# A change to a kernel

A Trainium2 kernel in Tile for eight cores. Each change is traced through the code before it is run; then its result is given, and at the end why.

## The inputs

From the reference program:

~~~python
kernel_name = 'mk_prb_d1_jaxref_r4_faa65b'
~~~

The reference program's inputs, by name, type and shape, before any split over the cores:

~~~text
L0_attn_x: bfloat16 [16, 512, 256]
L0_attn_Wq: bfloat16 [512, 256]
L0_attn_Wkv_down: bfloat16 [64, 256]
L0_attn_Wk_up: bfloat16 [512, 64]
L0_attn_Wv_up: bfloat16 [512, 64]
L0_attn_Wo: bfloat16 [256, 512]
L0_ffn_w_gate: bfloat16 [704, 256]
L0_ffn_w_up: bfloat16 [704, 256]
L0_ffn_w_down: bfloat16 [256, 704]
~~~

## The kernel

This version passes the check below.

~~~python
import concourse.bass as bass
from concourse import mybir
from concourse.kernels.custom_comms.mesh import tile_mesh_allgather_device
from concourse.libnrt import PhysicalAddress, get_dma_mask_from_physical, logical_to_physical_core_id
F32 = mybir.dt.float32
F16 = mybir.dt.float16
BF = mybir.dt.bfloat16
I32 = mybir.dt.int32
U16 = mybir.dt.uint16
A = mybir.AluOpType
AF = mybir.ActivationFunctionType
X = mybir.AxisListType.X
ALL = ("core_a", "core_b", "hbm")
GROUPS = [list(range(8))]
NT = 8
NH = 16
LEAD = 3
MAGIC = 1.5 * 2.0**22
NORM_ON_ACT = range(0, NH, 2)
def input_shard_spec():
    return {
        "L0_attn_x": (ALL, None, None),
        "L0_ffn_w_gate": (("core_a", "core_b"), "hbm"),
        "L0_ffn_w_up": (("core_a", "core_b"), "hbm"),
        "L0_ffn_w_down": (ALL, None),
    }
def gather_on_rank0(tc, cc, recv, out, mine):
    for arm in tc.SwitchCoreId([mybir.EngineType.Pool]):
        me = arm.logical % 8
        phys = [logical_to_physical_core_id(arm.logical - me + r, arm.node_id_4, trn_type="TRN2") for r in range(8)]
        masks = [get_dma_mask_from_physical(p, phys[0]) for p in phys]
        to = PhysicalAddress.from_phys(phys[0])
        cc.remote_dma(out[:, me], mine, remote_sem=recv, pid=to.pnc, routing_id=to.rid, dma_engine_mask=masks[me])
        if me == 0:
            cc.wait_inc(recv, sum(m.bit_count() for m in masks), acquire=[out])
def v16(ap):
    return ap.rearrange("p (b j) -> p b j", j=16)
def ajb(ap):
    return ap.rearrange("p (a j b) -> p a j b", a=4, j=16)
def bc(ap):
    return ap.rearrange("p (a b) -> p a b", a=4)[:, :, None, :].to_broadcast([128, 4, 16, 11])
def fp4_grid(nc, pool, P, F, y, y3, out, scale_bc, tag):
    e = pool.tile([P, F], F32, name="e_" + tag, bufs=2 if tag == "x" else 1)
    nc.vector.tensor_scalar(e[:].bitcast(I32), y.bitcast(I32), 0x7F800000, None, A.bitwise_and)
    nc.vector.tensor_scalar(e[:], e[:], 1.0, MAGIC, A.max, A.mult)
    nc.gpsimd.tensor_tensor(y, y, e[:], A.add)
    nc.gpsimd.tensor_tensor(y, y, e[:], A.subtract)
    nc.gpsimd.tensor_tensor(out, y3, scale_bc, A.mult)
def kernel(tc, ins, outs):
    nc = tc.nc
    out = outs[0]
    x = ins["L0_attn_x"]
    with (
        tc.sbuf_pool(name="const", bufs=1) as cp,
        tc.sbuf_pool(name="work", bufs=2) as wp,
        tc.sbuf_pool(name="pexp", bufs=3) as ep,
        tc.psum_pool(name="psA", bufs=2) as pA,
        tc.psum_pool(name="psB", bufs=3) as pB,
        tc.psum_pool(name="psC", bufs=3) as pC,
        tc.manual_schedule(engines={mybir.EngineType.PE}),
    ):
        xb = cp.tile([128, NT, 256], BF, name="xb")
        xf = x[:, :, :].rearrange("b (t p) d -> p (b t) d", p=128)
        nc.sync.dma_start(out=xb[:, 0:2, :], in_=xf[:, 0:2, :])
        nc.scalar.dma_start(out=xb[:, 2:4, :], in_=xf[:, 2:4, :])
        wkv = cp.tile([64, 256], BF, name="wkv")
        nc.scalar.dma_start(out=wkv[:], in_=ins["L0_attn_Wkv_down"][:, :])
        wk = cp.tile([128, 4, 64], BF, name="wk")
        nc.scalar.dma_start(out=wk[:], in_=ins["L0_attn_Wk_up"][:, :].rearrange("(k p) m -> p k m", p=128))
        wq = cp.tile([128, 4, 256], BF, name="wq")
        nc.scalar.dma_start(out=wq[:], in_=ins["L0_attn_Wq"][:, :].rearrange("(k p) m -> p k m", p=128))
        for i in range(2, 4):
            nc.sync.dma_start(out=xb[:, 2 * i : 2 * i + 2, :], in_=xf[:, 2 * i : 2 * i + 2, :])
        wgu = cp.tile([88, 4, 128], BF, name="wgu")
        nc.sync.dma_start(out=wgu[:, 0:2, :], in_=ins["L0_ffn_w_gate"][:, :].rearrange("(h p) c -> p h c", p=88))
        nc.sync.dma_start(out=wgu[:, 2:4, :], in_=ins["L0_ffn_w_up"][:, :].rearrange("(h p) c -> p h c", p=88))
        wd = cp.tile([32, 704], BF, name="wd")
        nc.sync.dma_start(out=wd[:], in_=ins["L0_ffn_w_down"][:, :])
        wv = cp.tile([128, 4, 64], BF, name="wv")
        nc.sync.dma_start(out=wv[:], in_=ins["L0_attn_Wv_up"][:, :].rearrange("(k p) m -> p k m", p=128))
        wo = cp.tile([128, 2, 512], BF, name="wo")
        nc.sync.dma_start(out=wo[:], in_=ins["L0_attn_Wo"][:, :].rearrange("(k p) m -> p k m", p=128))
        warm = cp.tile([128, 512], BF, name="warm")
        nc.vector.memset(warm[:], 0.0)
        mhalf = cp.tile([128, 4], F32, name="mhalf")
        nc.vector.memset(mhalf[:], -0.5)
        idf = cp.tile([128, 128], F32, name="idf")
        nc.gpsimd.memset(idf[:], 0.0)
        nc.gpsimd.affine_select(
            out=idf[:], in_=idf[:], compare_op=A.not_equal, fill=1.0, base=0,
            pattern=[[-1, 128]], channel_multiplier=1,
        )
        idh = cp.tile([128, 128], F16, name="idh")
        nc.vector.tensor_copy(idh[:], idf[:])
        idb = cp.tile([128, 128], BF, name="idb")
        nc.vector.tensor_copy(idb[:], idf[:])
        LT = [cp.tile([128, 1024], F16, name=f"LT{i}") for i in range(2)]
        QA = [cp.tile([128, 8, 512], F16, name=f"QA{i}") for i in range(2)]
        LR = [slice(0, 64), slice(64, 128)]
        ZR = [slice(64, 128), slice(0, 64)]
        OR = [slice(64, 65), slice(0, 1)]
        for i in range(2):
            eng = (nc.vector, nc.gpsimd)[i]
            eng.memset(LT[i][ZR[i], :], 0.0)
            eng.memset(LT[i][OR[i], :], -1.0)
            for g in (0, 4):
                eng.memset(QA[i][ZR[i], g : g + 4, :], 0.0)
        Ln = cp.tile([128, NT, 65], F16, name="Ln")
        nc.gpsimd.memset(Ln[:, :, 64:65], 1.0)
        def warm_up(n):
            for _ in range(n):
                pwm = pB.tile([128, 512], F32, name="pwm", tag="B")
                nc.tensor.matmul(pwm[:], warm[:, 0:128], warm[:], start=True, stop=True)
        st = cp.tile([128, NT, 6], F32, name="st")
        mv = cp.tile([128, NT, 2], F32, name="mv")
        rstd = cp.tile([128, NT], F32, name="rstd")
        nmean = cp.tile([128, NT], F32, name="nmean")
        xn = cp.tile([128, NT, 256], F16, name="xn")
        xn32 = cp.tile([128, NT, 256], F32, name="xn32")
        xnT = cp.tile([128, 2, 1024], F16, name="xnT")
        def layernorm(hb):
            ts = range(4 * hb, 4 * hb + 4)
            sl = slice(4 * hb, 4 * hb + 4)
            sl = slice(4 * hb, 4 * hb + 4)
            for t in ts:
                nc.vector.bn_stats(st[:, t, :], xb[:, t, :])
                nc.vector.bn_aggr(mv[:, t, :], st[:, t, :])
            nc.vector.tensor_scalar(rstd[:, sl], mv[:, sl, 1], 1e-5, None, A.add)
            nc.gpsimd.tensor_tensor(rstd[:, sl], rstd[:, sl], mhalf[:], A.pow)
            nc.vector.scalar_tensor_tensor(nmean[:, sl], mv[:, sl, 0], -1.0, rstd[:, sl], A.mult, A.mult)
            for t in ts:
                nc.vector.tensor_scalar(xn[:, t, :], xb[:, t, :], mv[:, t, 0:1], rstd[:, t : t + 1], A.subtract, A.mult)
        def xn_transpose(hb):
            ts = range(4 * hb, 4 * hb + 4)
            for k in range(2):
                pt = pC.tile([128, 4, 128], F16, name="pt", tag="C")
                for t in ts:
                    nc.tensor.transpose(pt[:, t - 4 * hb, :], xn[:, t, k * 128 : k * 128 + 128], idh[:])
                nc.scalar.copy(xnT[:, k, hb * 512 : hb * 512 + 512], pt[:].rearrange("p a b -> p (a b)"))
        wkvT = cp.tile([128, 2, 128], F16, name="wkvT")
        Mw = cp.tile([128, 2, 4, 128], F16, name="Mw")
        def weights_qk():
            pw = pC.tile([128, 2, 64], BF, name="pw", tag="C")
            for k in range(2):
                nc.tensor.transpose(pw[:, k, :], wkv[:, k * 128 : k * 128 + 128], idb[0:64, 0:64])
            nc.scalar.copy(wkvT[:, :, 0:64], pw[:])
            nc.scalar.copy(wkvT[:, :, 64:128], pw[:])
            for par in range(2):
                pm = pA.tile([128, 2, 4, 64], F32, name="pm", tag="A")
                for mt in range(2):
                    for pr in range(4):
                        nc.tensor.matmul(
                            pm[:, mt, pr, :],
                            wq[64 * par : 64 * par + 64, pr, mt * 128 : mt * 128 + 128],
                            wk[64 * par : 64 * par + 64, pr, :],
                            start=True, stop=True,
                        )
                nc.scalar.mul(Mw[:, :, :, 64 * par : 64 * par + 64], pm[:], 0.125)
        def latents(b):
            tk = slice(b * 512, b * 512 + 512)
            pl = pA.tile([128, 512], F32, name="pl", tag="A")
            for k in range(2):
                nc.tensor.matmul(pl[:], wkvT[:, k, :], xnT[:, k, tk], start=(k == 0), stop=(k == 1))
            nc.vector.tensor_copy(LT[0][0:64, tk], pl[0:64, :])
            nc.scalar.copy(LT[1][64:128, tk], pl[64:128, :])
        def latents_n(b):
            pn = pA.tile([128, 4, 64], F32, name="pn", tag="A")
            for t in range(4):
                for k in range(2):
                    nc.tensor.matmul(
                        pn[:, t, :], xnT[:, k, (4 * b + t) * 128 : (4 * b + t + 1) * 128], wkvT[:, k, 0:64],
                        start=(k == 0), stop=(k == 1),
                    )
            nc.scalar.copy(Ln[:, 4 * b : 4 * b + 4, 0:64], pn[:])
        def queries(g):
            b, pr = divmod(g, 4)
            pq = pC.tile([128, 512], F32, name="pq", tag="C")
            for k in range(2):
                nc.tensor.matmul(
                    pq[:], Mw[:, k, pr, :], xnT[:, k, b * 512 : b * 512 + 512], start=(k == 0), stop=(k == 1)
                )
            nc.scalar.copy(QA[0][0:64, g, :], pq[0:64, :])
            nc.scalar.copy(QA[1][64:128, g, :], pq[64:128, :])
        def quant_w(w3, P, NB, tag):
            F = NB * 16
            am = wp.tile([P, NB], F32, name="am_" + tag)
            nc.vector.tensor_reduce(am[:], w3, X, A.max, apply_absolute_value=True)
            nc.vector.tensor_scalar(am[:], am[:], 1.0 / 6.0, 1e-12, A.mult, A.max)
            iv = wp.tile([P, NB], F32, name="iv_" + tag)
            nc.vector.reciprocal(iv[:], am[:])
            nc.vector.tensor_scalar(iv[:], iv[:], 1.0 - 2.0**-22, None, A.mult)
            y = wp.tile([P, F], F32, name="y_" + tag, bufs=1)
            nc.gpsimd.tensor_tensor(v16(y[:]), w3, iv[:, :, None].to_broadcast([P, NB, 16]), A.mult)
            return y, am
        wguq = cp.tile([88, 4, 128], F16, name="wguq")
        wdq = cp.tile([32, 704], F16, name="wdq")
        wsend = cp.tile([128, 544], F16, name="wsend")
        wall = cp.tile([128, 8, 544], F16, name="wall")
        def quant_weights():
            nc.gpsimd.memset(wsend[64:128, 512:544], 0.0)
            fl = "p a b -> p (a b)"
            y, am = quant_w(v16(wgu[:].rearrange(fl)), 88, 32, "gu")
            fp4_grid(
                nc, wp, 88, 512, y[:], v16(y[:]), v16(wguq[:].rearrange(fl)), am[:, :, None].to_broadcast([88, 32, 16]), "gu"
            )
            y, am = quant_w(v16(wd[:]), 32, 44, "d")
            fp4_grid(
                nc, wp, 32, 704, y[:], y[:].rearrange("p (a b j) -> p a b j", a=4, j=16),
                wdq[:].rearrange("p (a j b) -> p a b j", a=4, j=16),
                am[:].rearrange("p (a b) -> p a b", a=4)[:, :, :, None].to_broadcast([32, 4, 11, 16]), "d",
            )
        def send_weights():
            pg = pC.tile([128, 4, 88], F16, name="pg", tag="C")
            for i in range(4):
                nc.tensor.transpose(pg[:, i, :], wguq[:, i, :], idh[0:88, 0:88])
            nc.vector.tensor_copy(
                wsend[:, 0:352].rearrange("p (m j b) -> p m j b", m=2, j=16),
                pg[:].rearrange("p a b -> p (a b)").rearrange("p (m b j) -> p m j b", m=2, j=16),
            )
            pd = pC.tile([128, 6, 32], F16, name="pd", tag="C")
            for c in range(6):
                n = 128 if c < 5 else 64
                nc.tensor.transpose(pd[0:n, c, :], wdq[:, c * 128 : c * 128 + n], idh[0:32, 0:32])
            ds = wsend[:, 352:544].rearrange("p (c o) -> p c o", c=6)
            nc.vector.tensor_copy(ds[:, 0:5, :], pd[:, 0:5, :])
            nc.vector.tensor_copy(ds[0:64, 5, :], pd[0:64, 5, :])
            tile_mesh_allgather_device(tc, wall[:], wsend[:], "R p f -> S p R f", replica_groups=GROUPS)
        wak = wall[:].rearrange("p (a k) n -> p a k n", k=2)
        def w_up(m, k, hf):
            return wak[:, 2 * hf : 2 * hf + 2, k, 176 * m : 176 * m + 176]
        def w_down(c):
            return wall[:, :, 352 + 32 * c : 384 + 32 * c]
        woT = cp.tile([128, 4, 256], BF, name="woT")
        BT = cp.tile([128, 4, 256], F16, name="BT")
        def weights_vo(step):
            if step == 0:
                pwo = pC.tile([128, 4, 256], BF, name="pwo", tag="C")
                for dt_ in range(4):
                    for ot in range(2):
                        nc.tensor.transpose(
                            pwo[:, dt_, ot * 128 : ot * 128 + 128], wo[:, ot, dt_ * 128 : dt_ * 128 + 128], idb[:]
                        )
                nc.scalar.copy(woT[:], pwo[:])
                return
            half = step - 1
            pb = pC.tile([128, 2, 256], F32, name="pb", tag="C")
            for par in range(2):
                ps = slice(64 * par, 64 * par + 64)
                for i in range(2):
                    pr = 2 * half + i
                    nc.tensor.matmul(pb[ps, i, :], wv[ps, pr, :], woT[ps, pr, :], start=True, stop=True)
            nc.scalar.copy(BT[:, 2 * half : 2 * half + 2, :], pb[:])
        xq = cp.tile([128, NT, 256], F16, name="xq")
        xqT = cp.tile([128, 2, 1024], F16, name="xqT")
        def normal_x(t2):
            for t in (t2, t2 + 1):
                nc.scalar.activation(
                    xn32[:, t, :], xb[:, t, :], AF.Identity, bias=nmean[:, t : t + 1], scale=rstd[:, t : t + 1]
                )
        def quant_x(t2):
            fl = "p t (b j) -> p (t b) j"
            d3 = xn32[:, t2 : t2 + 2, :].rearrange(fl, j=16)
            am = wp.tile([128, 32], F32, name="am_x")
            nc.vector.tensor_reduce(am[:], d3, X, A.max, apply_absolute_value=True)
            nc.vector.tensor_scalar(am[:], am[:], 1.0 / 6.0, 1e-12, A.mult, A.max)
            iv = wp.tile([128, 32], F32, name="iv_x")
            nc.vector.reciprocal(iv[:], am[:])
            y = wp.tile([128, 512], F32, name="y_x")
            nc.gpsimd.tensor_tensor(v16(y[:]), d3, iv[:, :, None].to_broadcast([128, 32, 16]), A.mult)
            fp4_grid(
                nc, wp, 128, 512, y[:], v16(y[:]), xq[:, t2 : t2 + 2, :].rearrange(fl, j=16),
                am[:, :, None].to_broadcast([128, 32, 16]), "x",
            )
        def xq_transpose(t2):
            px = pC.tile([128, 2, 2, 128], F16, name="px", tag="C")
            for i in range(2):
                for k in range(2):
                    nc.tensor.transpose(px[:, k, i, :], xq[:, t2 + i, k * 128 : k * 128 + 128], idh[:])
            nc.scalar.copy(xqT[:, :, t2 * 128 : t2 * 128 + 256], px[:].rearrange("p k t c -> p k (t c)"))
        On = cp.tile([128, NT, 512], F16, name="On")
        OT = cp.tile([128, 4, 1024], F16, name="OT")
        mcs, PTs, pos_ = {}, {}, {}
        def head(h):
            g, par = divmod(h, 2)
            return g, par, g // 4, g % 4
        def s_max(h, qt):
            g, par, b, pr = head(h)
            if par == 0 and qt == 0:
                mcs[g] = wp.tile([128, 2, 4], F16, name="mc", bufs=3)
            ps = pB.tile([128, 512], F32, name="ps", tag="B")
            nc.tensor.matmul(
                ps[:], QA[par][:, g, qt:512:4], LT[par][:, b * 512 : b * 512 + 512],
                start=True, stop=True,
            )
            nc.vector.tensor_reduce(mcs[g][:, par, qt : qt + 1], ps[:], X, A.max)
            if qt == 3:
                nc.sync.dma_start(out=QA[par][OR[par], g, :], in_=mcs[g][:, par, :])
        def scores(h, kt):
            g, par, b, pr = head(h)
            if kt == 0:
                PTs[h] = ep.tile([128, 4, 512], F16, name="PT")
            sT = pA.tile([128, 512], F32, name="sT", tag="A")
            ks = slice((4 * b + kt) * 128, (4 * b + kt) * 128 + 128)
            nc.tensor.matmul(sT[:], LT[par][:, ks], QA[par][:, g, :], start=True, stop=True)
            nc.scalar.activation(PTs[h][:, kt, :], sT[:], AF.Exp)
        def av(h, qt):
            g, par, b, pr = head(h)
            if qt == 0:
                pos_[h] = pC.tile([128, 4, 65], F32, name="po", tag="C")
            for kt in range(4):
                nc.tensor.matmul(
                    pos_[h][:, qt, :], PTs[h][:, kt, qt * 128 : qt * 128 + 128], Ln[:, 4 * b + kt, :],
                    start=(kt == 0), stop=(kt == 3),
                )
            if qt == 3:
                po = pos_[h]
                rl = wp.tile([128, 4], F32, name="rl")
                nc.vector.reciprocal(rl[:], po[:, :, 64])
                hh = 2 * pr + par
                if h in NORM_ON_ACT:
                    for q in range(4):
                        nc.scalar.mul(On[:, 4 * b + q, hh * 64 : hh * 64 + 64], po[:, q, 0:64], rl[:, q : q + 1])
                else:
                    nc.vector.tensor_tensor(
                        On[:, 4 * b : 4 * b + 4, hh * 64 : hh * 64 + 64], po[:, :, 0:64],
                        rl[:, :, None].to_broadcast([128, 4, 64]), A.mult,
                    )
        def o_transpose(g):
            b, pr = divmod(g, 4)
            pot = pC.tile([128, 4, 128], F16, name="pot", tag="C")
            for qt in range(4):
                nc.tensor.transpose(pot[:, qt, :], On[:, 4 * b + qt, pr * 128 : pr * 128 + 128], idh[:])
            nc.scalar.copy(OT[:, pr, b * 512 : b * 512 + 512], pot[:].rearrange("p a b -> p (a b)"))
        def scores2(s, i):
            qh, h = s // 8, 8 + s % 8
            g, par, b, pr = head(h)
            if i == 0:
                PTs[NH + s] = ep.tile([128, 4, 256], F16, name="PT2")
            pool, tag = (pA, "A") if s < 6 or i == 0 else (pB, "B")
            sT = pool.tile([128, 2, 256], F32, name="sT2", tag=tag)
            for k in range(2):
                ks = slice((4 + 2 * i + k) * 128, (4 + 2 * i + k) * 128 + 128)
                nc.tensor.matmul(
                    sT[:, k, :], LT[par][:, ks], QA[par][:, g, 256 * qh : 256 * qh + 256], start=True, stop=True
                )
            nc.scalar.activation(PTs[NH + s][:, 2 * i : 2 * i + 2, :], sT[:], AF.Exp)
        def av2(s, i):
            qh, hh_ = s // 8, s % 8
            if i == 0:
                pos_[NH + s] = pC.tile([128, 2, 65], F32, name="po2", tag="C")
            po = pos_[NH + s]
            for kt in range(4):
                nc.tensor.matmul(
                    po[:, i, :], PTs[NH + s][:, kt, i * 128 : i * 128 + 128], Ln[:, 4 + kt, :],
                    start=(kt == 0), stop=(kt == 3),
                )
            if i == 1:
                rl = wp.tile([128, 2], F32, name="rl2")
                nc.vector.reciprocal(rl[:], po[:, :, 64])
                t0 = 4 + 2 * qh
                if s % 2 == 0:
                    for q in range(2):
                        nc.scalar.mul(On[:, t0 + q, hh_ * 64 : hh_ * 64 + 64], po[:, q, 0:64], rl[:, q : q + 1])
                else:
                    nc.vector.tensor_tensor(
                        On[:, t0 : t0 + 2, hh_ * 64 : hh_ * 64 + 64], po[:, :, 0:64],
                        rl[:, :, None].to_broadcast([128, 2, 64]), A.mult,
                    )
        def o_transpose2(pr, qh):
            t0 = 4 + 2 * qh
            pot = pC.tile([128, 2, 128], F16, name="pot2", tag="C")
            for q in range(2):
                nc.tensor.transpose(pot[:, q, :], On[:, t0 + q, pr * 128 : pr * 128 + 128], idh[:])
            nc.scalar.copy(OT[:, pr, t0 * 128 : t0 * 128 + 256], pot[:].rearrange("p a b -> p (a b)"))
        hh = cp.tile([128, NT, 704], F16, name="hh")
        mine = cp.tile([128, NT, 256], BF, name="mine")
        acc = cp.tile([128, 2, 256], F32, name="acc")
        hqT_s = {}
        hq_s = [cp.tile([128, 768], BF, name=f"hq{i}") for i in range(3)]
        for i in range(3):
            nc.gpsimd.memset(hq_s[i][:, 704:768], 0.0)
        def ffn_up(t, hf):
            pgu = []
            for m, pool, tag in ((0, pA, "A"), (1, pC, "C")):
                p2 = pool.tile([128, 2, 176], F32, name="p2" + tag, tag=tag)
                for k in range(2):
                    nc.tensor.matmul(
                        p2[:], xqT[:, k, t * 128 : t * 128 + 128], w_up(m, k, hf), start=(k == 0), stop=(k == 1)
                    )
                pgu.append(p2)
            sg = wp.tile([128, 2, 176], F32, name="sg", bufs=3)
            nc.scalar.activation(sg[:], pgu[0][:], AF.Silu)
            nc.vector.scalar_tensor_tensor(
                hh[:, t, 352 * hf : 352 * hf + 352].rearrange("p (a n) -> p a n", a=2),
                sg[:], 2.0**-7, pgu[1][:], A.mult, A.mult,
            )
        def ffn_quant(t):
            h = hh[:, t, :]
            hm = wp.tile([128, 44], F32, name="hm", bufs=3)
            nc.vector.tensor_reduce(hm[:], h.rearrange("p (a j b) -> p a b j", a=4, j=16), X, A.max, apply_absolute_value=True)
            nc.vector.tensor_scalar(hm[:], hm[:], 2.0**21 / 6.0, 1e-12 * 2.0**14, A.mult, A.max)
            hi = wp.tile([128, 44], F32, name="hi", bufs=3)
            nc.vector.reciprocal(hi[:], hm[:])
            hi16 = wp.tile([128, 44], F16, name="hi16", bufs=3)
            nc.vector.tensor_scalar(hi16[:], hi[:], 128.0, 60000.0, A.mult, A.min)
            yh = wp.tile([128, 704], F16, name="yh", bufs=3)
            nc.vector.tensor_tensor(ajb(yh[:]), ajb(h), bc(hi16[:]), A.mult)
            yu = yh[:].bitcast(U16)
            nc.vector.tensor_scalar(yu, yu, 255, None, A.add)
            nc.vector.tensor_scalar(yu, yu, 0xFE00, None, A.bitwise_and)
            nc.gpsimd.tensor_tensor(ajb(hq_s[t % 3][:, 0:704]), ajb(yh[:]), bc(hm[:]), A.mult)
        def hq_transpose(t):
            pht = pC.tile([128, 6, 128], BF, name="pht", tag="C")
            for c in range(6):
                nc.tensor.transpose(pht[:, c, :], hq_s[t % 3][:, c * 128 : c * 128 + 128], idb[:])
            hqT = wp.tile([128, 6, 128], BF, name="hqT")
            if t < 4:
                nc.scalar.copy(hqT[:], pht[:])
            else:
                nc.vector.tensor_copy(hqT[:], pht[:])
            hqT_s[t] = hqT
        def ffn_down(t, prs):
            hqT = hqT_s.pop(t)
            pf = pC.tile([128, 256], F32, name="pf", tag="C")
            nc.tensor.matmul(pf[:], idb[:], xb[:, t, :], start=True, stop=False)
            for pr in prs:
                nc.tensor.matmul(pf[:], OT[:, pr, t * 128 : t * 128 + 128], BT[:, pr, :], start=False, stop=False)
            pf3 = pf[:].rearrange("p (r o) -> p r o", r=8)
            for c in range(6):
                nc.tensor.matmul(pf3, hqT[:, c, :], w_down(c), start=False, stop=(c == 5))
            if len(prs) == 4:
                nc.scalar.copy(mine[:, t, :], pf[:])
            else:
                nc.scalar.copy(acc[:, t - 6, :], pf[:])
        def attn_out(t, prs):
            pf = pC.tile([128, 256], F32, name="pf2", tag="C")
            for pr in prs:
                nc.tensor.matmul(
                    pf[:], OT[:, pr, t * 128 : t * 128 + 128], BT[:, pr, :], start=(pr == prs[0]), stop=(pr == prs[-1])
                )
            nc.vector.tensor_tensor(mine[:, t, :], pf[:], acc[:, t - 6, :], A.add)
        of = out[:, :, :].rearrange("(r b) (t p) d -> p r b t d", r=8, p=128)
        CH = ((0, 2), (2, 2), (4, 2), (6, 1), (7, 1))
        evs = {t0: cp.tile([128, 8, n, 256], BF, name=f"every{t0}") for t0, n in CH}
        def clear_out():
            for e in evs.values():
                nc.gpsimd.memset(e[:].bitcast(F32), 0.0)
        def send_out(i):
            t0, n = CH[i]
            gather_on_rank0(tc, cc, cc.sems[i], evs[t0][:], mine[:, t0 : t0 + n, :])
            for t in range(n):
                nc.sync.dma_start(out=of[:, :, t0 // 4, t0 % 4 + t, :], in_=evs[t0][:, :, t, :])
        due, clock = [], [0]
        def later(n, f, *a):
            due.append((clock[0] + n, f, a))
        def tick():
            now = [d for d in due if d[0] <= clock[0]]
            due[:] = [d for d in due if d[0] > clock[0]]
            for _, f, a in now:
                f(*a)
            clock[0] += 1
        def head_av(h, qt):
            av(h, qt)
            if qt == 3 and h % 2 == 1:
                later(4, o_transpose, h // 2)
        def unit_av(s, i):
            av2(s, i)
            if i == 1 and s % 2 == 1:
                later(4 if s < 15 else 1, o_transpose2, s % 8 // 2, s // 8)
        warm_up(14)
        weights_qk()
        layernorm(0)
        xn_transpose(0)
        latents(0)
        queries(0)
        maxes = [(h, qt) for h in range(NH) for qt in range(4)]
        def next_max(n=1):
            for _ in range(n):
                if maxes:
                    s_max(*maxes.pop(0))
        next_max(4)
        queries(1)
        latents_n(0)
        next_max(4)
        for n in range(LEAD - 2):
            if n % 2 == 0:
                queries(2 + n // 2)
            next_max(4)
        layernorm(1)
        later(0, queries, 2 + (LEAD - 1) // 2)
        if LEAD < 4:
            later(7, queries, 3)
        later(1, quant_weights)
        later(5, xn_transpose, 1)
        later(9, latents, 1)
        later(10, latents_n, 1)
        for n in range(4):
            later(12 + 4 * n, queries, 4 + n)
            later((10, 13, 17, 21)[n], normal_x, 2 * n)
            later((10, 13, 17, 21)[n], quant_x, 2 * n)
            later(20 + 4 * n, xq_transpose, 2 * n)
        later(11, send_weights)
        for n in range(3):
            later((14, 18, 19)[n], weights_vo, n)
        for h in range(8):
            for i in range(4):
                scores(h, i)
                next_max()
                if i == 3:
                    for qt in range(4):
                        later(2 + qt, head_av, h, qt)
                tick()
        clear_out()
        for t in range(NT):
            for hf in range(2):
                ffn_up(t, hf)
                if hf == 1:
                    next_max()
                tick()
        base = clock[0]
        with tc.collective(replica_groups=GROUPS, shared_outs=[e[:] for e in evs.values()], sems=len(CH)) as cc:
            for t in range(NT):
                q = max(0, 3 * t - 2)
                later(q, ffn_quant, t)
                later(q + 6, hq_transpose, t)
                d = (9, 12, 15, 18, 23, 24, 27, 31)[t]
                later(d, ffn_down, t, range((4, 4, 4, 4, 4, 4, 1, 2)[t]))
                if t in (1, 3, 5):
                    later(d + 1, send_out, t // 2)
            for s in range(16):
                for i in range(2):
                    scores2(s, i)
                    next_max(1 if s >= 4 else 2)
                    if i == 1:
                        for q in range(2):
                            later(2 + q, unit_av, s, q)
                    tick()
            while due:
                tick()
            for t in (6, 7):
                attn_out(t, range(1 if t == 6 else 2, 4))
                send_out(t - 3)
~~~

## The check

Each version is built for the chip and then run in the instruction-level simulator with its race detector on. The run must end, and the outputs must be finite and agree with the reference within bounds. A version can fail by a data race, a semaphore race, a deadlock, NaN or inf, wrong values, a read of memory that it has not written, or a refusal by the build. The simulator fills memory that was never written with NaN and refuses most reads of bytes that still belong to an earlier tile. Tile gives a tile its slot at its first write; tiles of one tag take their slots in the order in which the code first writes them, while other ready work may be reordered; a deadlock over slots is found when the kernel is built.

## Change 1, to the kernel above

~~~diff
--- before.py
+++ after.py
@@ -14,7 +14,9 @@
 GROUPS = [list(range(8))]
 NT = 8
 NH = 16
-LEAD = 3
+LEAD = 2
+ET = mybir.EngineType
+MANUAL = {ET.PE, ET.DVE, ET.Activation, ET.Pool}
 MAGIC = 1.5 * 2.0**22
 NORM_ON_ACT = range(0, NH, 2)
 def input_shard_spec():
@@ -39,12 +41,12 @@
     return ap.rearrange("p (a j b) -> p a j b", a=4, j=16)
 def bc(ap):
     return ap.rearrange("p (a b) -> p a b", a=4)[:, :, None, :].to_broadcast([128, 4, 16, 11])
-def fp4_grid(nc, pool, P, F, y, y3, out, scale_bc, tag):
-    e = pool.tile([P, F], F32, name="e_" + tag, bufs=2 if tag == "x" else 1)
-    nc.vector.tensor_scalar(e[:].bitcast(I32), y.bitcast(I32), 0x7F800000, None, A.bitwise_and)
-    nc.vector.tensor_scalar(e[:], e[:], 1.0, MAGIC, A.max, A.mult)
-    nc.gpsimd.tensor_tensor(y, y, e[:], A.add)
-    nc.gpsimd.tensor_tensor(y, y, e[:], A.subtract)
+def fp4_exponent(nc, y, e):
+    nc.vector.tensor_scalar(e.bitcast(I32), y.bitcast(I32), 0x7F800000, None, A.bitwise_and)
+    nc.vector.tensor_scalar(e, e, 1.0, MAGIC, A.max, A.mult)
+def fp4_grid(nc, y, e, y3, out, scale_bc):
+    nc.gpsimd.tensor_tensor(y, y, e, A.add)
+    nc.gpsimd.tensor_tensor(y, y, e, A.subtract)
     nc.gpsimd.tensor_tensor(out, y3, scale_bc, A.mult)
 def kernel(tc, ins, outs):
     nc = tc.nc
@@ -57,8 +59,17 @@
         tc.psum_pool(name="psA", bufs=2) as pA,
         tc.psum_pool(name="psB", bufs=3) as pB,
         tc.psum_pool(name="psC", bufs=3) as pC,
-        tc.manual_schedule(engines={mybir.EngineType.PE}),
+        tc.manual_schedule(engines=MANUAL),
     ):
+        due, clock = [], [0]
+        def later(n, f, *a):
+            due.append((clock[0] + n, f, a))
+        def tick():
+            now = [d for d in due if d[0] <= clock[0]]
+            due[:] = [d for d in due if d[0] > clock[0]]
+            for _, f, a in now:
+                f(*a)
+            clock[0] += 1
         xb = cp.tile([128, NT, 256], BF, name="xb")
         xf = x[:, :, :].rearrange("b (t p) d -> p (b t) d", p=128)
         nc.sync.dma_start(out=xb[:, 0:2, :], in_=xf[:, 0:2, :])
@@ -91,9 +102,9 @@
             pattern=[[-1, 128]], channel_multiplier=1,
         )
         idh = cp.tile([128, 128], F16, name="idh")
-        nc.vector.tensor_copy(idh[:], idf[:])
         idb = cp.tile([128, 128], BF, name="idb")
-        nc.vector.tensor_copy(idb[:], idf[:])
+        dummy = cp.tile([128, 4], F32, name="dummy")
+        nc.scalar.activation(dummy[:], mhalf[:], AF.Exp)
         LT = [cp.tile([128, 1024], F16, name=f"LT{i}") for i in range(2)]
         QA = [cp.tile([128, 8, 512], F16, name=f"QA{i}") for i in range(2)]
         LR = [slice(0, 64), slice(64, 128)]
@@ -118,18 +129,18 @@
         xn = cp.tile([128, NT, 256], F16, name="xn")
         xn32 = cp.tile([128, NT, 256], F32, name="xn32")
         xnT = cp.tile([128, 2, 1024], F16, name="xnT")
-        def layernorm(hb):
-            ts = range(4 * hb, 4 * hb + 4)
+        def ln_stats(t):
+            nc.vector.bn_stats(st[:, t, :], xb[:, t, :])
+            nc.vector.bn_aggr(mv[:, t, :], st[:, t, :])
+        def ln_rstd(hb):
             sl = slice(4 * hb, 4 * hb + 4)
-            sl = slice(4 * hb, 4 * hb + 4)
-            for t in ts:
-                nc.vector.bn_stats(st[:, t, :], xb[:, t, :])
-                nc.vector.bn_aggr(mv[:, t, :], st[:, t, :])
             nc.vector.tensor_scalar(rstd[:, sl], mv[:, sl, 1], 1e-5, None, A.add)
             nc.gpsimd.tensor_tensor(rstd[:, sl], rstd[:, sl], mhalf[:], A.pow)
+        def ln_xn(t):
+            nc.vector.tensor_scalar(xn[:, t, :], xb[:, t, :], mv[:, t, 0:1], rstd[:, t : t + 1], A.subtract, A.mult)
+        def ln_nmean(hb):
+            sl = slice(4 * hb, 4 * hb + 4)
             nc.vector.scalar_tensor_tensor(nmean[:, sl], mv[:, sl, 0], -1.0, rstd[:, sl], A.mult, A.mult)
-            for t in ts:
-                nc.vector.tensor_scalar(xn[:, t, :], xb[:, t, :], mv[:, t, 0:1], rstd[:, t : t + 1], A.subtract, A.mult)
         def xn_transpose(hb):
             ts = range(4 * hb, 4 * hb + 4)
             for k in range(2):
@@ -181,35 +192,49 @@
                 )
             nc.scalar.copy(QA[0][0:64, g, :], pq[0:64, :])
             nc.scalar.copy(QA[1][64:128, g, :], pq[64:128, :])
-        def quant_w(w3, P, NB, tag):
-            F = NB * 16
-            am = wp.tile([P, NB], F32, name="am_" + tag)
-            nc.vector.tensor_reduce(am[:], w3, X, A.max, apply_absolute_value=True)
-            nc.vector.tensor_scalar(am[:], am[:], 1.0 / 6.0, 1e-12, A.mult, A.max)
-            iv = wp.tile([P, NB], F32, name="iv_" + tag)
-            nc.vector.reciprocal(iv[:], am[:])
-            nc.vector.tensor_scalar(iv[:], iv[:], 1.0 - 2.0**-22, None, A.mult)
-            y = wp.tile([P, F], F32, name="y_" + tag, bufs=1)
-            nc.gpsimd.tensor_tensor(v16(y[:]), w3, iv[:, :, None].to_broadcast([P, NB, 16]), A.mult)
-            return y, am
         wguq = cp.tile([88, 4, 128], F16, name="wguq")
         wdq = cp.tile([32, 704], F16, name="wdq")
         wsend = cp.tile([128, 544], F16, name="wsend")
         wall = cp.tile([128, 8, 544], F16, name="wall")
-        def quant_weights():
-            nc.gpsimd.memset(wsend[64:128, 512:544], 0.0)
-            fl = "p a b -> p (a b)"
-            y, am = quant_w(v16(wgu[:].rearrange(fl)), 88, 32, "gu")
-            fp4_grid(
-                nc, wp, 88, 512, y[:], v16(y[:]), v16(wguq[:].rearrange(fl)), am[:, :, None].to_broadcast([88, 32, 16]), "gu"
-            )
-            y, am = quant_w(v16(wd[:]), 32, 44, "d")
-            fp4_grid(
-                nc, wp, 32, 704, y[:], y[:].rearrange("p (a b j) -> p a b j", a=4, j=16),
-                wdq[:].rearrange("p (a j b) -> p a b j", a=4, j=16),
-                am[:].rearrange("p (a b) -> p a b", a=4)[:, :, :, None].to_broadcast([32, 4, 11, 16]), "d",
-            )
-        def send_weights():
+        nc.gpsimd.memset(wsend[64:128, 512:544], 0.0)
+        wspec = {
+            "gu": (88, 32, wgu[:].rearrange("p a b -> p (a b)")),
+            "d": (32, 44, wd[:]),
+        }
+        wst = {}
+        for tag, (P, NB, _) in wspec.items():
+            F = NB * 16
+            wst[tag] = [
+                cp.tile([P, n], F32, name=f"w{i}_{tag}") for i, n in enumerate((NB, NB, F, F))
+            ]
+        def wq_scale(tag):
+            P, NB, w = wspec[tag]
+            am = wst[tag][0]
+            nc.vector.tensor_reduce(am[:], v16(w), X, A.max, apply_absolute_value=True)
+        def wq_inv(tag):
+            am, iv, _, _ = wst[tag]
+            nc.vector.tensor_scalar(am[:], am[:], 1.0 / 6.0, 1e-12, A.mult, A.max)
+            nc.vector.reciprocal(iv[:], am[:])
+        def wq_ratio(tag):
+            P, NB, w = wspec[tag]
+            am, iv, y, _ = wst[tag]
+            nc.vector.tensor_scalar(iv[:], iv[:], 1.0 - 2.0**-22, None, A.mult)
+            nc.gpsimd.tensor_tensor(v16(y[:]), v16(w), iv[:, :, None].to_broadcast([P, NB, 16]), A.mult)
+        def wq_grid(tag):
+            am, _, y, e = wst[tag]
+            fp4_exponent(nc, y[:], e[:])
+            if tag == "gu":
+                fp4_grid(
+                    nc, y[:], e[:], v16(y[:]), v16(wguq[:].rearrange("p a b -> p (a b)")),
+                    am[:, :, None].to_broadcast([88, 32, 16]),
+                )
+            else:
+                fp4_grid(
+                    nc, y[:], e[:], y[:].rearrange("p (a b j) -> p a b j", a=4, j=16),
+                    wdq[:].rearrange("p (a j b) -> p a b j", a=4, j=16),
+                    am[:].rearrange("p (a b) -> p a b", a=4)[:, :, :, None].to_broadcast([32, 4, 11, 16]),
+                )
+        def send_gu():
             pg = pC.tile([128, 4, 88], F16, name="pg", tag="C")
             for i in range(4):
                 nc.tensor.transpose(pg[:, i, :], wguq[:, i, :], idh[0:88, 0:88])
@@ -217,6 +242,7 @@
                 wsend[:, 0:352].rearrange("p (m j b) -> p m j b", m=2, j=16),
                 pg[:].rearrange("p a b -> p (a b)").rearrange("p (m b j) -> p m j b", m=2, j=16),
             )
+        def send_d():
             pd = pC.tile([128, 6, 32], F16, name="pd", tag="C")
             for c in range(6):
                 n = 128 if c < 5 else 64
@@ -224,6 +250,8 @@
             ds = wsend[:, 352:544].rearrange("p (c o) -> p c o", c=6)
             nc.vector.tensor_copy(ds[:, 0:5, :], pd[:, 0:5, :])
             nc.vector.tensor_copy(ds[0:64, 5, :], pd[0:64, 5, :])
+            later(1, send_all)
+        def send_all():
             tile_mesh_allgather_device(tc, wall[:], wsend[:], "R p f -> S p R f", replica_groups=GROUPS)
         wak = wall[:].rearrange("p (a k) n -> p a k n", k=2)
         def w_up(m, k, hf):
@@ -257,20 +285,29 @@
                 nc.scalar.activation(
                     xn32[:, t, :], xb[:, t, :], AF.Identity, bias=nmean[:, t : t + 1], scale=rstd[:, t : t + 1]
                 )
+        fl = "p t (b j) -> p (t b) j"
         def quant_x(t2):
-            fl = "p t (b j) -> p (t b) j"
             d3 = xn32[:, t2 : t2 + 2, :].rearrange(fl, j=16)
             am = wp.tile([128, 32], F32, name="am_x")
             nc.vector.tensor_reduce(am[:], d3, X, A.max, apply_absolute_value=True)
+            later(1, quant_x1, t2, d3, am)
+        def quant_x1(t2, d3, am):
             nc.vector.tensor_scalar(am[:], am[:], 1.0 / 6.0, 1e-12, A.mult, A.max)
+            later(1, quant_x2, t2, d3, am)
+        def quant_x2(t2, d3, am):
             iv = wp.tile([128, 32], F32, name="iv_x")
             nc.vector.reciprocal(iv[:], am[:])
             y = wp.tile([128, 512], F32, name="y_x")
             nc.gpsimd.tensor_tensor(v16(y[:]), d3, iv[:, :, None].to_broadcast([128, 32, 16]), A.mult)
+            later(3, quant_x3, t2, am, y)
+        def quant_x3(t2, am, y):
+            e = wp.tile([128, 512], F32, name="e_x")
+            fp4_exponent(nc, y[:], e[:])
             fp4_grid(
-                nc, wp, 128, 512, y[:], v16(y[:]), xq[:, t2 : t2 + 2, :].rearrange(fl, j=16),
-                am[:, :, None].to_broadcast([128, 32, 16]), "x",
+                nc, y[:], e[:], v16(y[:]), xq[:, t2 : t2 + 2, :].rearrange(fl, j=16),
+                am[:, :, None].to_broadcast([128, 32, 16]),
             )
+            later(6, xq_transpose, t2)
         def xq_transpose(t2):
             px = pC.tile([128, 2, 2, 128], F16, name="px", tag="C")
             for i in range(2):
@@ -289,9 +326,10 @@
                 mcs[g] = wp.tile([128, 2, 4], F16, name="mc", bufs=3)
             ps = pB.tile([128, 512], F32, name="ps", tag="B")
             nc.tensor.matmul(
-                ps[:], QA[par][:, g, qt:512:4], LT[par][:, b * 512 : b * 512 + 512],
-                start=True, stop=True,
+                ps[:], QA[par][:, g, qt:512:4], LT[par][:, b * 512 : b * 512 + 512], start=True, stop=True
             )
+            return g, par, qt, ps
+        def s_max_reduce(g, par, qt, ps):
             nc.vector.tensor_reduce(mcs[g][:, par, qt : qt + 1], ps[:], X, A.max)
             if qt == 3:
                 nc.sync.dma_start(out=QA[par][OR[par], g, :], in_=mcs[g][:, par, :])
@@ -313,18 +351,23 @@
                     start=(kt == 0), stop=(kt == 3),
                 )
             if qt == 3:
-                po = pos_[h]
                 rl = wp.tile([128, 4], F32, name="rl")
-                nc.vector.reciprocal(rl[:], po[:, :, 64])
-                hh = 2 * pr + par
-                if h in NORM_ON_ACT:
-                    for q in range(4):
-                        nc.scalar.mul(On[:, 4 * b + q, hh * 64 : hh * 64 + 64], po[:, q, 0:64], rl[:, q : q + 1])
-                else:
-                    nc.vector.tensor_tensor(
-                        On[:, 4 * b : 4 * b + 4, hh * 64 : hh * 64 + 64], po[:, :, 0:64],
-                        rl[:, :, None].to_broadcast([128, 4, 64]), A.mult,
-                    )
+                nc.vector.reciprocal(rl[:], pos_[h][:, :, 64])
+                later(1, norm, h, rl)
+        def norm(h, rl):
+            g, par, b, pr = head(h)
+            po = pos_[h]
+            hh = 2 * pr + par
+            if h in NORM_ON_ACT:
+                for q in range(4):
+                    nc.scalar.mul(On[:, 4 * b + q, hh * 64 : hh * 64 + 64], po[:, q, 0:64], rl[:, q : q + 1])
+            else:
+                nc.vector.tensor_tensor(
+                    On[:, 4 * b : 4 * b + 4, hh * 64 : hh * 64 + 64], po[:, :, 0:64],
+                    rl[:, :, None].to_broadcast([128, 4, 64]), A.mult,
+                )
+            if h % 2 == 1:
+                later(2, o_transpose, h // 2)
         def o_transpose(g):
             b, pr = divmod(g, 4)
             pot = pC.tile([128, 4, 128], F16, name="pot", tag="C")
@@ -357,15 +400,20 @@
             if i == 1:
                 rl = wp.tile([128, 2], F32, name="rl2")
                 nc.vector.reciprocal(rl[:], po[:, :, 64])
-                t0 = 4 + 2 * qh
-                if s % 2 == 0:
-                    for q in range(2):
-                        nc.scalar.mul(On[:, t0 + q, hh_ * 64 : hh_ * 64 + 64], po[:, q, 0:64], rl[:, q : q + 1])
-                else:
-                    nc.vector.tensor_tensor(
-                        On[:, t0 : t0 + 2, hh_ * 64 : hh_ * 64 + 64], po[:, :, 0:64],
-                        rl[:, :, None].to_broadcast([128, 2, 64]), A.mult,
-                    )
+                later(1, norm2, s, rl)
+        def norm2(s, rl):
+            qh, hh_ = s // 8, s % 8
+            po = pos_[NH + s]
+            t0 = 4 + 2 * qh
+            if s % 2 == 0:
+                for q in range(2):
+                    nc.scalar.mul(On[:, t0 + q, hh_ * 64 : hh_ * 64 + 64], po[:, q, 0:64], rl[:, q : q + 1])
+            else:
+                nc.vector.tensor_tensor(
+                    On[:, t0 : t0 + 2, hh_ * 64 : hh_ * 64 + 64], po[:, :, 0:64],
+                    rl[:, :, None].to_broadcast([128, 2, 64]), A.mult,
+                )
+                later(2, o_transpose2, s % 8 // 2, qh)
         def o_transpose2(pr, qh):
             t0 = 4 + 2 * qh
             pot = pC.tile([128, 2, 128], F16, name="pot2", tag="C")
@@ -390,21 +438,30 @@
                 pgu.append(p2)
             sg = wp.tile([128, 2, 176], F32, name="sg", bufs=3)
             nc.scalar.activation(sg[:], pgu[0][:], AF.Silu)
+            later(1, ffn_h, t, hf, sg, pgu)
+        def ffn_h(t, hf, sg, pgu):
             nc.vector.scalar_tensor_tensor(
                 hh[:, t, 352 * hf : 352 * hf + 352].rearrange("p (a n) -> p a n", a=2),
                 sg[:], 2.0**-7, pgu[1][:], A.mult, A.mult,
             )
         def ffn_quant(t):
-            h = hh[:, t, :]
             hm = wp.tile([128, 44], F32, name="hm", bufs=3)
-            nc.vector.tensor_reduce(hm[:], h.rearrange("p (a j b) -> p a b j", a=4, j=16), X, A.max, apply_absolute_value=True)
+            nc.vector.tensor_reduce(
+                hm[:], hh[:, t, :].rearrange("p (a j b) -> p a b j", a=4, j=16), X, A.max, apply_absolute_value=True
+            )
+            later(1, ffn_quant1, t, hm)
+        def ffn_quant1(t, hm):
             nc.vector.tensor_scalar(hm[:], hm[:], 2.0**21 / 6.0, 1e-12 * 2.0**14, A.mult, A.max)
             hi = wp.tile([128, 44], F32, name="hi", bufs=3)
             nc.vector.reciprocal(hi[:], hm[:])
+            later(1, ffn_quant2, t, hm, hi)
+        def ffn_quant2(t, hm, hi):
             hi16 = wp.tile([128, 44], F16, name="hi16", bufs=3)
             nc.vector.tensor_scalar(hi16[:], hi[:], 128.0, 60000.0, A.mult, A.min)
             yh = wp.tile([128, 704], F16, name="yh", bufs=3)
-            nc.vector.tensor_tensor(ajb(yh[:]), ajb(h), bc(hi16[:]), A.mult)
+            nc.vector.tensor_tensor(ajb(yh[:]), ajb(hh[:, t, :]), bc(hi16[:]), A.mult)
+            later(1, ffn_quant3, t, hm, yh)
+        def ffn_quant3(t, hm, yh):
             yu = yh[:].bitcast(U16)
             nc.vector.tensor_scalar(yu, yu, 255, None, A.add)
             nc.vector.tensor_scalar(yu, yu, 0xFE00, None, A.bitwise_and)
@@ -414,7 +471,7 @@
             for c in range(6):
                 nc.tensor.transpose(pht[:, c, :], hq_s[t % 3][:, c * 128 : c * 128 + 128], idb[:])
             hqT = wp.tile([128, 6, 128], BF, name="hqT")
-            if t < 4:
+            if t < 5:
                 nc.scalar.copy(hqT[:], pht[:])
             else:
                 nc.vector.tensor_copy(hqT[:], pht[:])
@@ -450,91 +507,105 @@
             gather_on_rank0(tc, cc, cc.sems[i], evs[t0][:], mine[:, t0 : t0 + n, :])
             for t in range(n):
                 nc.sync.dma_start(out=of[:, :, t0 // 4, t0 % 4 + t, :], in_=evs[t0][:, :, t, :])
-        due, clock = [], [0]
-        def later(n, f, *a):
-            due.append((clock[0] + n, f, a))
-        def tick():
-            now = [d for d in due if d[0] <= clock[0]]
-            due[:] = [d for d in due if d[0] > clock[0]]
-            for _, f, a in now:
-                f(*a)
-            clock[0] += 1
-        def head_av(h, qt):
-            av(h, qt)
-            if qt == 3 and h % 2 == 1:
-                later(4, o_transpose, h // 2)
-        def unit_av(s, i):
-            av2(s, i)
-            if i == 1 and s % 2 == 1:
-                later(4 if s < 15 else 1, o_transpose2, s % 8 // 2, s // 8)
-        warm_up(14)
+        maxes = [(h, qt) for h in range(NH) for qt in range(4)]
+        pend = []
+        def next_max(n=1):
+            for _ in range(n):
+                if maxes:
+                    pend.append(s_max(*maxes.pop(0)))
+        def reduce_max(n=2):
+            for _ in range(n):
+                if pend:
+                    s_max_reduce(*pend.pop(0))
+        warm_up(12)
+        nc.vector.tensor_copy(idb[:], idf[:])
+        nc.vector.tensor_copy(idh[:], idf[:])
         weights_qk()
-        layernorm(0)
+        warm_up(4)
+        for t in range(4):
+            ln_stats(t)
+        ln_rstd(0)
+        for t in range(4):
+            ln_xn(t)
         xn_transpose(0)
         latents(0)
         queries(0)
-        maxes = [(h, qt) for h in range(NH) for qt in range(4)]
-        def next_max(n=1):
-            for _ in range(n):
-                if maxes:
-                    s_max(*maxes.pop(0))
-        next_max(4)
+        next_max(3)
+        ln_stats(4)
         queries(1)
+        reduce_max(1)
+        next_max(1)
         latents_n(0)
-        next_max(4)
-        for n in range(LEAD - 2):
-            if n % 2 == 0:
-                queries(2 + n // 2)
-            next_max(4)
-        layernorm(1)
-        later(0, queries, 2 + (LEAD - 1) // 2)
-        if LEAD < 4:
-            later(7, queries, 3)
-        later(1, quant_weights)
-        later(5, xn_transpose, 1)
-        later(9, latents, 1)
-        later(10, latents_n, 1)
+        reduce_max(1)
+        next_max(1)
+        reduce_max(1)
+        next_max(1)
+        reduce_max(1)
+        next_max(1)
+        for t in range(5, 8):
+            later(t - 5, ln_stats, t)
+        later(3, ln_rstd, 1)
+        later(0, wq_scale, "gu")
+        later(1, wq_inv, "gu")
+        later(2, wq_ratio, "gu")
+        later(1, wq_scale, "d")
+        later(2, wq_inv, "d")
+        later(3, wq_ratio, "d")
+        later(6, wq_grid, "gu")
+        later(8, wq_grid, "d")
+        for t in range(4, 8):
+            later(5 + (t - 4) // 2, ln_xn, t)
+        later(7, ln_nmean, 0)
+        later(7, ln_nmean, 1)
+        later(0, queries, 2)
+        later(4, queries, 3)
+        later(8, xn_transpose, 1)
+        later(11, latents, 1)
+        later(12, latents_n, 1)
         for n in range(4):
-            later(12 + 4 * n, queries, 4 + n)
-            later((10, 13, 17, 21)[n], normal_x, 2 * n)
-            later((10, 13, 17, 21)[n], quant_x, 2 * n)
-            later(20 + 4 * n, xq_transpose, 2 * n)
-        later(11, send_weights)
+            later(13 + 4 * n, queries, 4 + n)
+            later((8, 12, 16, 20)[n], normal_x, 2 * n)
+            later((10, 14, 18, 22)[n], quant_x, 2 * n)
+        later(13, send_gu)
+        later(16, send_d)
         for n in range(3):
-            later((14, 18, 19)[n], weights_vo, n)
+            later((22, 24, 26)[n], weights_vo, n)
         for h in range(8):
             for i in range(4):
                 scores(h, i)
-                next_max()
+                reduce_max()
                 if i == 3:
                     for qt in range(4):
-                        later(2 + qt, head_av, h, qt)
+                        later(2 + qt, av, h, qt)
                 tick()
-        clear_out()
+                next_max()
+        later(4, clear_out)
         for t in range(NT):
             for hf in range(2):
                 ffn_up(t, hf)
-                if hf == 1:
+                reduce_max()
+                tick()
+                if (2 * t + hf) % 4 != 3:
                     next_max()
-                tick()
         base = clock[0]
         with tc.collective(replica_groups=GROUPS, shared_outs=[e[:] for e in evs.values()], sems=len(CH)) as cc:
             for t in range(NT):
-                q = max(0, 3 * t - 2)
+                q = max(1, 3 * t - 2)
                 later(q, ffn_quant, t)
-                later(q + 6, hq_transpose, t)
-                d = (9, 12, 15, 18, 23, 24, 27, 31)[t]
+                later(q + 7, hq_transpose, t)
+                d = (10, 12, 15, 18, 23, 24, 27, 31)[t]
                 later(d, ffn_down, t, range((4, 4, 4, 4, 4, 4, 1, 2)[t]))
                 if t in (1, 3, 5):
                     later(d + 1, send_out, t // 2)
             for s in range(16):
                 for i in range(2):
                     scores2(s, i)
-                    next_max(1 if s >= 4 else 2)
+                    reduce_max()
                     if i == 1:
                         for q in range(2):
-                            later(2 + q, unit_av, s, q)
+                            later(2 + q, av2, s, q)
                     tick()
+                    next_max()
             while due:
                 tick()
             for t in (6, 7):
~~~

### Trace

1. The hunks, in order.
 - Constants: `LEAD` becomes 2, and `MANUAL` puts PE, DVE, Activation and Pool in written order.
 - `fp4_grid` splits into `fp4_exponent` and `fp4_grid`; `e` is passed in.
 - `due`, `later`, `tick` move to the top. The `idh`/`idb` copies move behind `warm_up(12)`; `dummy` is new.
 - `layernorm` splits into `ln_stats`, `ln_rstd`, `ln_xn`, `ln_nmean`.
 - Weight quantisation gets persistent `cp` tiles `w0..w3` per tag; `send_weights` becomes `send_gu`, `send_d`, `send_all`.
 - `quant_x` becomes a chain of deferred calls. `s_max` loses its reduction to `s_max_reduce` (tag B held longer).
 - `norm`, `norm2`, `ffn_h` are deferred one tick (tag C held longer); `ffn_quant` becomes four steps.
 - The driver schedule is rewritten: `pend`, `reduce_max`, new ticks, `clear_out` at +4.

2. Names and first reads. `idb` is first read in `weights_qk()`, after `nc.vector.tensor_copy(idb[:], idf[:])`; `idh` is first read in `xn_transpose(0)`, later still. `dummy` reads `mhalf`, whose memset stands above it. `fl` is now in kernel scope before `quant_x`. `norm` has its own local `hh`, so the tile `hh` is untouched. No call of `head_av`, `unit_av`, `layernorm` or `quant_weights` remains.

3. Space. Added: gu (32+32+512+512)·4 = 4352 B, d (44+44+704+704)·4 = 5984 B, plus the small `dummy`. Removed from `wp`: gu 512+4096, d 704+5632 = 10944 B. There is no growth apart from padding.

4. Tag B, 3 slots: can `pend` hold four tiles? `next_max(3)` fills three; then four rounds of one reduce and one max give 7 issued, 4 reduced, 3 pending. Tick 0: reduce 2, issue 1, 2 pending. Tick 1: 0 left, then 1. From there one is pending. Never above three, and each reduction precedes the fourth write.

5. Is the row of maxima in `QA` before `scores(h, 0)`? Four reductions precede tick 0, so head 0's DMA is written. After tick n ≥ 1, n+7 are reduced. Before tick 4h that is 4h+6, against a need of 4h+4; head 7 has 34 against 32. After tick 31, 39 are issued and 38 reduced. The FFN loop issues 12 more and ends with 51 reduced. In the last phase, 51+(m−1) are reduced before tick m: s=4 needs 52 and has 58; s=6 needs 60 and has 62; s=7 needs 64 and has 51+13 = 64. This is exact: index 63 is issued after tick 12, reduced at tick 13, and read by `scores2(7, 0)` at tick 14. It holds with no margin.

6. Do the maxima have their queries? Index n+7 is issued after tick n. Index 16 (g=2) is at tick 9, `queries(2)` at 0. Index 24 is at tick 17, `queries(3)` at 4. Index 32 (g=4) is at tick 25; `latents` at 11, `queries(4)` at 13, g=7 at 25 while index 56 comes in the last phase. Satisfied.

7. LayerNorm half 1: `ln_stats(4)` early, 5 to 7 at ticks 0 to 2, `ln_rstd(1)` 3, `ln_xn` 5 and 6, `xn_transpose(1)` 8, `latents` 11. `ln_nmean` 7 precedes `normal_x` 8. Each reader follows its writer.

8. Weights: gu scale 0, inv 1, ratio 2, grid 6, send 13; d runs 1, 2, 3, 8, 16, and `send_all` 17. `wsend[64:128, 512:544]` is zeroed at setup, so every byte the gather reads is written. `ffn_up` starts at tick 32.

9. `quant_x` starts at 10, 14, 18, 22; y at +2, grid at +5, transpose at 21, 25, 29, 33. `am_x` lives five ticks with a start every four, so two slots suffice. `ffn_up` for t=6 is at tick 44, after 33.

10. Tag C, 3 slots, head loop. `po` of h starts at 4h+5; `norm(h)` is at 4h+9, listed after `av(h+1, 0)`, so two `po` overlap briefly. Every other C tile there is consumed inside its own function, so at most three are live.

11. Tag C at tick 33 is the tight place. `ffn_up(1)` leaves po6, p2C of trip 0 and p2C of trip 1 live. `tick()` then runs in order of addition: `xq_transpose(6)`, `av(7, 0)`, `ffn_h` of trip 0, `norm(6)`. So `px` is a fourth tile before any release is written. Is this a cycle? PE stops at `px`. The DVE instruction that frees a slot is `ffn_h` of trip 0; it needs `sg` and both p2 tiles of trip 0, all earlier on ACT and PE. Ahead of it on DVE are only the tick-33 max reduction and older work, with their matmuls already issued. No DVE instruction stands between that waits on `px`.

12. Continuing: `ffn_h` frees a slot, `px` is transposed, ACT copies it and frees it, `av(7, 0)` takes po7. `norm(6)` stands behind that copy on ACT and has its `rl` from tick 32. No cycle, only a stall. Ticks 34 to 37 hold po7 and two p2C, three in all; `norm(7)` comes at 37. At tick 39 `o_transpose(3)` precedes `ffn_h`, with two p2C plus `pot`: three.

13. Last phase. `ffn_h` of trip 15 runs at base+0, before `ffn_quant(0)` at +1. `po2` runs from 2s+3 to 2s+5, two overlapping plus one transient. PT2: s starts at 2s and is last read at 2s+4; s+3 starts at 2s+6. Three slots suffice.

14. `hqT`, 2 slots: transposes at 8, 8, 11, 14, 17, 20, 23, 26; `ffn_down` at 10, 12, 15, 18, 23, 24, 27, 31. At 23, `ffn_down(4)` was added before `hq_transpose(6)`, so only t=5 and 6 are live. `hm`, 3 slots: at +4 `ffn_quant(2)` is the third live. `hq_s[t % 3]` is rewritten at q+3 = 10 for t=3, after the transpose at 8.

15. `OT`: `o_transpose2` is at 2s+7. s=7 gives 21 against `ffn_down(4)` at 23; s=9 gives 25 against 27; s=11 gives 29 against 31; s=15 gives 37, inside `while due`, before `attn_out`. All written in time.

16. Pool order across cores. Rank 0's Pool holds in `cc.wait_inc` at base+13 ahead of later `hq_s` writes. In the printed `gather_on_rank0` only rank 0's arm has `cc.wait_inc`, so that call does not keep other ranks from their sends. `clear_out` at tick 36 still precedes `tc.collective`. The inside of `tile_mesh_allgather_device` is not printed.

17. Operands: new Pool work stays in SBUF, which meets the Trainium skill's PSUM page, where GpSimd cannot touch PSUM. PSUM is read only by ACT and DVE. The arithmetic is unchanged.

18. Weighing: no fault was found. The riskiest access is `px` at tick 33, closed by `later(1, ffn_h, t, hf, sg, pgu)`, whose DVE work does not depend on `px`; next is the max of head 15, exactly in time. A pass is expected; the remaining doubt is slot handling at build.

Verdict before the run: it passes the check (chance of passing: 77 in 100).

### Result

The version passed the check.

## Why change 1 passed

A near version read memory that it had not written, or went out of bounds:

~~~text
concourse.bass_interp.WorkerFailure: Worker process crashed during simulation: 1 (exit code 1), 2 (exit code 1), 3 (exit code 1), 4 (exit code 1), 5 (exit code 1), 7 (exit code 1), 8 (exit code 1)
Worker 1 raised RuntimeError: Attempt to read data for sbuf tensor idb_144 (id: 18) accessed memory that's uninitialized
(The other workers' errors are in this exception's `raised`, and on stderr.)
~~~

From that version to this one:

~~~diff
--- before.py
+++ after.py
@@ -519,4 +519,6 @@
                     s_max_reduce(*pend.pop(0))
         warm_up(12)
+        nc.vector.tensor_copy(idb[:], idf[:])
+        nc.vector.tensor_copy(idh[:], idf[:])
         weights_qk()
         warm_up(4)
@@ -524,6 +526,4 @@
             ln_stats(t)
         ln_rstd(0)
-        nc.vector.tensor_copy(idh[:], idf[:])
-        nc.vector.tensor_copy(idb[:], idf[:])
         for t in range(4):
             ln_xn(t)
~~~

The easiest break is the identity tile `idb`. The change moves its filling copy out of the set-up into the driver schedule, so the place of the call decides whether the copy is traced before the first read. The first reader is in `weights_qk()`: `nc.tensor.transpose(pw[:, k, :], wkv[:, k * 128 : k * 128 + 128], idb[0:64, 0:64])`. In the passing version `nc.vector.tensor_copy(idb[:], idf[:])` stands above that call, so the transpose has a writer to depend on.

The near version had both identity copies below `ln_rstd(0)`, after `weights_qk()`. Its message names `idb_144` as uninitialized in a read, which fits. `idh` was not at risk there: its first reader, `xn_transpose(0)`, follows both places. In the starting kernel the copies stood at the tile allocations, ahead of every reader.

The rule comes from the code and the message: a read traced before any write of its bytes has nothing to wait for.

The other risks close by count. At most three score tiles are live under tag B. Index 63 of the maxima is reduced one tick before `scores2(7, 0)`. At the crowded tag C tick, `ffn_h` frees a slot without needing `px`.

On a chip. No chip run of this version is shown, and a pass in the simulator leaves that open.

The trace in hindsight. The forecast was right. Step 2 decided it: it put the `idb` copy ahead of `weights_qk()`, the exact order that the near version broke. Step 18 nevertheless ranked `px` as the riskiest access.

Step 16 is false in "Rank 0's Pool holds in `cc.wait_inc`": by default that call executes nothing and holds no engine; later accesses to `acquire=[out]`, here the output DMAs, wait for the count.

Recounted and right: 10944 B removed against 4352 + 5984 = 10336 B added, the maxima, the chain ticks, and the lives under tags C, `hqT` and `hm`.

Steps 11 and 12 assumed that any freed slot of tag C may serve `px`; the pass settles that doubt for this build. Step 16 left the unprinted all-gather open; the run found no fault in it.

To carry over. When a change moves the fill of a constant tile into a hand-ordered schedule, find the first reader of each such tile and check that the fill is written before that call; two tiles filled side by side can have different first readers.
